# Vector engine's group loops in the expert block peeled, with matching bounds on two DMA-semaphore waits

A Trainium2 kernel in raw Bass, reviewed for correctness before it was run.

## The reference

~~~python
import numpy as np
import jax
import jax.numpy as jnp
def _softmax(x, axis=-1):
    return jax.nn.softmax(x, axis=axis)
def _gelu(x):
    return jax.nn.gelu(x, approximate=True)
def _silu(x):
    return jax.nn.silu(x)
def _sigmoid(x):
    return jax.nn.sigmoid(x)
def _layernorm(x, axis=-1, eps=1e-05):
    m = jnp.mean(x, axis=axis, keepdims=True)
    v = jnp.var(x, axis=axis, keepdims=True)
    return (x - m) / jnp.sqrt(v + eps)
def _scatter_add(tgt, idx, src, axis=0):
    return tgt.at[idx].add(src)
def _segment_sum(src, seg, n):
    return jax.ops.segment_sum(src, seg, n)
kernel_name = 'mk_xattn_ffn_d1_seqx_r8_1c924b'
def setup_inputs(seed: int=0):
    np.random.seed(seed)
    _w = jnp.asarray
    def _rec_inputs():
        import jax
        import jax.numpy as jnp
        _rk = jax.random.key(seed)
        x = 7.22e-05 + 1 * jax.random.normal(jax.random.fold_in(_rk, 1), (128, 64, 128), jnp.float32)
        _lenS = 64 - jax.random.randint(jax.random.fold_in(_rk, 7), (128,), 0, max(1, 64 // 4) + 1, jnp.int32)
        _lenS2 = 64 - jax.random.randint(jax.random.fold_in(_rk, 8), (128,), 0, max(1, 64 // 4) + 1, jnp.int32)
        _ctx_1024P = jax.random.normal(jax.random.fold_in(_rk, 11), (128, 16, 128), jnp.float32)
        _ctx_1024c = jax.random.dirichlet(jax.random.fold_in(_rk, 511), 0.3 * jnp.ones((16,), jnp.float32), (128, 64))
        _ctx_1024t = jnp.einsum('bsk,bkd->bsd', _ctx_1024c, _ctx_1024P)
        _ctx_1024t = _ctx_1024t * jax.lax.rsqrt(jnp.mean(jnp.square(_ctx_1024t)) + 1e-12) * 0.953939
        ctx_1024 = 4.13588e-05 + 0.999923 * (_ctx_1024t + 0.3 * jax.random.normal(jax.random.fold_in(_rk, 611), (128, 64, 128), jnp.float32))
        return (x, ctx_1024)
    x, ctx_1024 = _rec_inputs()
    def _L0_xattn_setup():
        import jax, jax.numpy as jnp
        import numpy as np
        D_MODEL = 128
        HEADS = 16
        D_HEAD = D_MODEL // HEADS
        SEQ = 256
        C = 2
        K_TOP = int(C * np.log(SEQ))
        key = jax.random.key(seed)
        ks = jax.random.split(key, 5)
        s = 0.02
        return {'Q': jax.random.normal(ks[0], (4, SEQ, D_MODEL), jnp.float32), 'K': jax.random.normal(ks[1], (4, SEQ, D_MODEL), jnp.float32), 'V': jax.random.normal(ks[2], (4, SEQ, D_MODEL), jnp.float32), 'Wq': jax.random.normal(ks[3], (D_MODEL, D_HEAD), jnp.float32) * s, 'bq': jnp.zeros((D_HEAD,), jnp.float32), 'Wout': jax.random.normal(ks[4], (HEADS * D_HEAD, D_MODEL), jnp.float32) * s, 'bout': jnp.zeros((D_MODEL,), jnp.float32)}
    _L0_xattn_all = _L0_xattn_setup()
    _L0_xattn_in = {k: v for k, v in _L0_xattn_all.items() if k in ('Wq', 'bq', 'Wout', 'bout')}
    del _L0_xattn_all
    def _L0_ffn_setup():
        import jax, jax.numpy as jnp
        import numpy as np
        DIM, HEADS, FFN, E = (128, 16, 512, 8)
        B, S = (2, 128)
        EPS = 1e-05
        def _ln(x, g, b):
            mu = jnp.mean(x, axis=-1, keepdims=True)
            var = jnp.mean((x - mu) ** 2, axis=-1, keepdims=True)
            return (x - mu) * jax.lax.rsqrt(var + EPS) * g + b
        key = jax.random.key(seed)
        ks = jax.random.split(key, 20)
        sd = 0.02
        d, f = (DIM, FFN)
        return {'x': jax.random.normal(ks[0], (B, S, d), jnp.float32), 'ln1_g': jnp.ones((d,), jnp.float32), 'ln1_b': jnp.zeros((d,), jnp.float32), 'Wqkv': jax.random.normal(ks[1], (d, 3 * d), jnp.float32) * sd, 'bqkv': jnp.zeros((3 * d,), jnp.float32), 'Wo': jax.random.normal(ks[2], (d, d), jnp.float32) * sd, 'bo': jnp.zeros((d,), jnp.float32), 'ln2_g': jnp.ones((d,), jnp.float32), 'ln2_b': jnp.zeros((d,), jnp.float32), 'gate_w': jax.random.normal(ks[3], (d, E), jnp.float32) * sd, 'W1': jax.random.normal(ks[4], (E, d, f), jnp.float32) * sd, 'b1': jnp.zeros((E, f), jnp.float32), 'W2': jax.random.normal(ks[5], (E, f, d), jnp.float32) * sd, 'b2': jnp.zeros((E, d), jnp.float32), 'rW1': jax.random.normal(ks[6], (d, f), jnp.float32) * sd, 'rb1': jnp.zeros((f,), jnp.float32), 'rW2': jax.random.normal(ks[7], (f, d), jnp.float32) * sd, 'rb2': jnp.zeros((d,), jnp.float32), 'coef_w': jax.random.normal(ks[8], (d, 2), jnp.float32) * sd, 'coef_b': jnp.zeros((2,), jnp.float32)}
    _L0_ffn_all = _L0_ffn_setup()
    _L0_ffn_in = {k: v for k, v in _L0_ffn_all.items() if k in ('ln1_g', 'ln1_b', 'Wqkv', 'bqkv', 'Wo', 'bo', 'ln2_g', 'ln2_b', 'gate_w', 'W1', 'b1', 'W2', 'b2', 'rW1', 'rb1', 'rW2', 'rb2', 'coef_w', 'coef_b')}
    del _L0_ffn_all
    return {'x': x, 'ctx_1024': ctx_1024, 'L0_xattn_Wq': _L0_xattn_in['Wq'], 'L0_xattn_bq': _L0_xattn_in['bq'], 'L0_xattn_Wout': _L0_xattn_in['Wout'], 'L0_xattn_bout': _L0_xattn_in['bout'], 'L0_ffn_ln1_g': _L0_ffn_in['ln1_g'], 'L0_ffn_ln1_b': _L0_ffn_in['ln1_b'], 'L0_ffn_Wqkv': _L0_ffn_in['Wqkv'], 'L0_ffn_bqkv': _L0_ffn_in['bqkv'], 'L0_ffn_Wo': _L0_ffn_in['Wo'], 'L0_ffn_bo': _L0_ffn_in['bo'], 'L0_ffn_ln2_g': _L0_ffn_in['ln2_g'], 'L0_ffn_ln2_b': _L0_ffn_in['ln2_b'], 'L0_ffn_gate_w': _L0_ffn_in['gate_w'], 'L0_ffn_W1': _L0_ffn_in['W1'], 'L0_ffn_b1': _L0_ffn_in['b1'], 'L0_ffn_W2': _L0_ffn_in['W2'], 'L0_ffn_b2': _L0_ffn_in['b2'], 'L0_ffn_rW1': _L0_ffn_in['rW1'], 'L0_ffn_rb1': _L0_ffn_in['rb1'], 'L0_ffn_rW2': _L0_ffn_in['rW2'], 'L0_ffn_rb2': _L0_ffn_in['rb2'], 'L0_ffn_coef_w': _L0_ffn_in['coef_w'], 'L0_ffn_coef_b': _L0_ffn_in['coef_b']}
def reference(x, ctx_1024, L0_xattn_Wq, L0_xattn_bq, L0_xattn_Wout, L0_xattn_bout, L0_ffn_ln1_g, L0_ffn_ln1_b, L0_ffn_Wqkv, L0_ffn_bqkv, L0_ffn_Wo, L0_ffn_bo, L0_ffn_ln2_g, L0_ffn_ln2_b, L0_ffn_gate_w, L0_ffn_W1, L0_ffn_b1, L0_ffn_W2, L0_ffn_b2, L0_ffn_rW1, L0_ffn_rb1, L0_ffn_rW2, L0_ffn_rb2, L0_ffn_coef_w, L0_ffn_coef_b):
    import jax
    import jax.numpy as jnp
    def _L0_xattn_ref(Q, K, V, Wq, bq, Wout, bout):
        import jax, jax.numpy as jnp
        import numpy as np
        D_MODEL = 128
        HEADS = 16
        D_HEAD = D_MODEL // HEADS
        SEQ = 256
        C = 2
        K_TOP = int(C * np.log(SEQ))
        B, L, _ = Q.shape
        q = (Q @ Wq + bq).transpose(0, 2, 1)
        k_ = (K @ Wq + bq).transpose(0, 2, 1)
        v = (V @ Wq + bq).transpose(0, 2, 1)
        Qf = jnp.fft.fft(q.astype(jnp.complex64))
        Kf = jnp.fft.fft(k_.astype(jnp.complex64))
        corr = jnp.real(jnp.fft.ifft(Qf * jnp.conj(Kf)))
        corr = corr.mean(axis=(0, 1))
        W_topk, I_topk = jax.lax.top_k(corr, K_TOP)
        W_topk = jax.nn.softmax(W_topk)
        def body(R, ws):
            w, shift = ws
            return (R + w * jnp.roll(v, -shift, axis=-1), None)
        R3, _ = jax.lax.scan(body, jnp.zeros_like(v), (W_topk, I_topk))
        R = jnp.broadcast_to(R3[:, None], (B, HEADS, D_HEAD, L)).reshape(B, L, HEADS * D_HEAD)
        return R @ Wout + bout
    def _L0_ffn_ref(x, ln1_g, ln1_b, Wqkv, bqkv, Wo, bo, ln2_g, ln2_b, gate_w, W1, b1, W2, b2, rW1, rb1, rW2, rb2, coef_w, coef_b):
        import jax, jax.numpy as jnp
        import numpy as np
        DIM, HEADS, FFN, E = (128, 16, 512, 8)
        B, S = (2, 128)
        EPS = 1e-05
        def _ln(x, g, b):
            mu = jnp.mean(x, axis=-1, keepdims=True)
            var = jnp.mean((x - mu) ** 2, axis=-1, keepdims=True)
            return (x - mu) * jax.lax.rsqrt(var + EPS) * g + b
        b, s, d = x.shape
        h, dh = (HEADS, d // HEADS)
        xn = _ln(x, ln1_g, ln1_b)
        qkv = xn @ Wqkv + bqkv
        q, k, v = jnp.split(qkv, 3, axis=-1)
        q = q.reshape(b, s, h, dh)
        k = k.reshape(b, s, h, dh)
        v = v.reshape(b, s, h, dh)
        scores = jnp.einsum('bqhd,bkhd->bhqk', q, k) / jnp.sqrt(jnp.float32(dh))
        attn = jax.nn.softmax(scores, axis=-1)
        ctx = jnp.einsum('bhqk,bkhd->bqhd', attn, v).reshape(b, s, d)
        x = x + ctx @ Wo + bo
        xn2 = _ln(x, ln2_g, ln2_b)
        xt = xn2.reshape(b * s, d)
        probs = jax.nn.softmax(xt @ gate_w, axis=-1)
        gate_val = jnp.max(probs, axis=-1, keepdims=True)
        expert_idx = jnp.argmax(probs, axis=-1)
        oh = jax.nn.one_hot(expert_idx, E, dtype=xt.dtype)
        xe = jnp.einsum('te,td->etd', oh, xt)
        he = jax.nn.gelu(jnp.einsum('etd,edf->etf', xe, W1) + b1[:, None, :], approximate=False)
        ye = jnp.einsum('etf,efd->etd', he, W2) + b2[:, None, :]
        moe_out = jnp.einsum('te,etd->td', oh, ye) * gate_val
        rm = jax.nn.gelu(xt @ rW1 + rb1, approximate=False) @ rW2 + rb2
        coef = jax.nn.softmax(xt @ coef_w + coef_b, axis=-1)
        ff = moe_out * coef[:, 0:1] + rm * coef[:, 1:2]
        return x + ff.reshape(b, s, d)
    x = x + _L0_xattn_ref(_layernorm(x, axis=-1), ctx_1024, ctx_1024, L0_xattn_Wq, L0_xattn_bq, L0_xattn_Wout, L0_xattn_bout)
    x = x + _L0_ffn_ref(_layernorm(x, axis=-1), L0_ffn_ln1_g, L0_ffn_ln1_b, L0_ffn_Wqkv, L0_ffn_bqkv, L0_ffn_Wo, L0_ffn_bo, L0_ffn_ln2_g, L0_ffn_ln2_b, L0_ffn_gate_w, L0_ffn_W1, L0_ffn_b1, L0_ffn_W2, L0_ffn_b2, L0_ffn_rW1, L0_ffn_rb1, L0_ffn_rW2, L0_ffn_rb2, L0_ffn_coef_w, L0_ffn_coef_b)
    return x
_drawn_inputs = setup_inputs
def setup_inputs(seed=0):
    import zlib
    import numpy as np
    out = dict(_drawn_inputs(seed))
    spreads = {'L0_xattn_bq': (0.0, 0.1),
     'L0_xattn_bout': (0.0, 0.1),
     'L0_ffn_ln1_g': (1.0, 0.6),
     'L0_ffn_ln1_b': (0.0, 0.8),
     'L0_ffn_bqkv': (0.0, 0.728),
     'L0_ffn_bo': (0.0, 0.1),
     'L0_ffn_ln2_g': (1.0, 0.6),
     'L0_ffn_ln2_b': (0.0, 0.8),
     'L0_ffn_b1': (0.0, 0.8),
     'L0_ffn_b2': (0.0, 0.8),
     'L0_ffn_rb1': (0.0, 0.8),
     'L0_ffn_rb2': (0.0, 0.889),
     'L0_ffn_coef_b': (0.0, 0.8)}
    factors = {'L0_ffn_Wqkv': 8.0,
     'L0_ffn_Wo': 4.627,
     'L0_ffn_gate_w': 8.0,
     'L0_ffn_W1': 8.0,
     'L0_ffn_W2': 8.0,
     'L0_ffn_rW1': 3.97,
     'L0_ffn_rW2': 3.623,
     'L0_ffn_coef_w': 8.0}
    for name, (base, spread) in spreads.items():
        noise = np.random.default_rng([zlib.crc32(name.encode()), seed]).standard_normal(out[name].shape)
        drawn = base * np.exp(spread * noise) if base else spread * noise
        out[name] = jnp.asarray(drawn.astype(out[name].dtype))
    for name, factor in factors.items():
        out[name] = (out[name] * factor).astype(out[name].dtype)
    return out
~~~

## The kernel before

This version passed the check below.

Parts that the change does not touch are left out, as marked.

~~~python
from contextlib import ExitStack
import concourse.bass as bass
from concourse import mybir
F32 = mybir.dt.float32
BF16 = mybir.dt.bfloat16
I32 = mybir.dt.int32
ALU = mybir.AluOpType
ACT = mybir.ActivationFunctionType
AX = mybir.AxisListType
P = 128
B, L, D = 128, 64, 128
NT = B * L // P
GT = 4
NG = NT // GT
GB = GT * P // L
DQ = 8
H, DH = 16, 8
E = 8
FF = 512
FC = FF // P
SLOTS = NT + E
K_TOP = 11
EPS = 1e-5
NEG = -3.0e38
W1W = FF + FC
C_G1, C_B1, C_G2, C_B2, C_BQ, C_BK, C_BV, C_RB1 = 0, 1, 2, 3, 4, 5, 6, 7
C_MQ = C_RB1 + FC
C_MK = C_MQ + 4
NCOL = C_MK + 2
def groups(eng, step, first, last, lo, hi):
    for g in range(first, lo):
        step(g, g % 2)
# ... lines 33 to 39 left out
def wait(eng, sem, count, most=NG):
# ... lines 41 to 44 left out
    eng.wait_ge(sem, count)
def nth(g, par, most=NG):
    if isinstance(g, int):
        g = min(g, most - 2 + par)
# ... lines 49 to 51 left out
def build(nc, a, out):
    ctx = ExitStack()
    with ctx:
        def sb(name, shape, dt=F32, scope=ctx):
            return scope.enter_context(nc.sbuf_tensor(name, shape, dt))
        def sem(name):
            return ctx.enter_context(nc.semaphore(name))
        bank = [ctx.enter_context(nc.psum_tensor(f"bank{i}", [P, 512], F32)) for i in range(6)]
        pair = ctx.enter_context(nc.psum_tensor("pair", [P, 2, 512], F32))
        corr_dram = nc.dram_tensor("corr_dram", [L, 2 * L], F32, kind="Internal").ap()
        shift_dram = nc.dram_tensor("shift_dram", [1, 2 * L], F32, kind="Internal").ap()
        xs_dram = nc.dram_tensor("xs_dram", [SLOTS * P, D], F32, kind="Internal").ap()
        ys_dram = nc.dram_tensor("ys_dram", [SLOTS * P, D], F32, kind="Internal").ap()
        xt_dram = nc.dram_tensor("xt_dram", [NG, P, GT * P], F32, kind="Internal").ap()
# ... lines 66 to 73 left out
        x2_dram = nc.dram_tensor("x2_dram", [B * L, D], F32, kind="Internal").ap()
        K = dict(x2_dram=x2_dram, nc=nc, a=a, out=out, sb=sb, sem=sem, bank=bank, pair=pair, cols=cols, ident=ident,
# ... lines 76 to 88 left out
def correlate(K, scope, vts, m2, cvec, wo):
# ... lines 90 to 117 left out
    NCONST = 7
# ... lines 119 to 121 left out
    with nc.Block() as block:
        @block.sync
        def _(sp):
            sp.dma_start(ident[:], a["ident"]).then_inc(s_const, 16)
            sp.dma_start(wq8[:], a["wq8"]).then_inc(s_const, 16)
            def load(g, par):
                if valid(g):
# ... lines 129 to 131 left out
                    sp.dma_start(xin[:, par], x_src[:, bass.ds(g * GT, GT), :]).then_inc(s_x[par], 16)
            groups(sp, load, 0, NG - 1, 2, NG)
        @block.gpsimd
        def _(pool):
# ... lines 136 to 143 left out
            def rstd(g, par):
                if valid(g + 1):
# ... lines 146 to 150 left out
                    pool.tensor_tensor(rs[:, o], ve[:, o], nhalf[:], ALU.pow).then_inc(p_rs, 1)
            groups(pool, rstd, -1, NG, 2, NG - 2)
        @block.vector
        def _(dve):
# ... lines 155 to 157 left out
            def step(g, par):
                o = 1 - par
                if valid(g + 1):
                    wait(dve, s_x[o], nth(g + 1, o), 16 * NG)
                    wait(dve, d_st, g)
                    for t in range(GT):
# ... lines 164 to 178 left out
                if valid(g - 1):
# ... lines 180 to 182 left out
                    nc.vector.tensor_tensor(
# ... lines 184 to 186 left out
                        ALU.add).then_inc(d_kq, 1)
            groups(dve, step, -1, NG, 2, NG - 2)
        @block.scalar
        def _(act):
            def step(g, par):
                if valid(g):
# ... lines 193 to 196 left out
                    nc.scalar.copy(xT[:, par], bank[2 + par][:]).then_inc(e_x, 1)
            groups(act, step, 0, NG - 1, 2, NG)
        @block.tensor
        def _(pe):
            pe.wait_ge(s_const, 32)
            pe.wait_ge(s_constp, 16 * NCONST)
            def step(g, par):
                if valid(g):
                    wait(pe, s_c[par], nth(g, par), 16 * NG)
                    wait(pe, e_c, g - 1)
                    for t in range(GT):
# ... lines 208 to 214 left out
                if valid(g - 1):
# ... lines 216 to 223 left out
                    last.then_inc(t_mm, 1)
            groups(pe, step, 0, NG, 2, NG)
    kT = sb("kT", [P, 4, P])
    qT = sb("qT", [P, 4, P])
# ... lines 228 to 330 left out
def attention(K, scope, vts, m2, cvec, wo):
# ... lines 332 to 381 left out
    s_c2, s_z = sem("s_c2"), sem("s_z")
    s_xi, s_xt, s_x2 = ([sem(f"{n}{i}") for i in range(2)] for n in ("s_xi", "s_xt", "s_x2"))
    x2_dst = K["x2_dram"].rearrange("(t p) d -> p t d", p=P)
    (t_a, t_b, t_q, t_k, t_v, t_o, t_b2, t_g, t_l) = (sem("t_" + n) for n in "a b q k v o b2 g l".split())
# ... lines 386 to 393 left out
    LO, HI = 4, NG - 2
    FIRST, LAST = -2, NG + 2
    x_src = a["x"].rearrange("(t p) d -> p t d", p=P)
    with nc.Block() as block:
        @block.sync
        def _(sp):
# ... lines 400 to 403 left out
            def step(g, par):
# ... lines 405 to 407 left out
                if valid(g + 2):
                    wait(sp, d_x2, g + 3)
                    sp.dma_start(x2_dst[:, bass.ds((g + 2) * GT, GT), :], x2[:, par]).then_inc(s_x2[par], 16)
                if valid(g - 2):
                    wait(sp, e_x2n, g - 1)
                    sp.dma_start(xt_dram[bass.ds(g - 2, 1)].rearrange("g p c -> p (g c)"),
                                 x2nT[:, par]).then_inc(s_xt[par], 16)
            groups(sp, step, -3, LAST, LO, NG - 4)
            for i in range(2):
                sp.wait_ge(s_xt[i], 8 * NG)
                sp.wait_ge(s_x2[i], 8 * NG)
            sp.wait_ge(d_c, 1)
            zdst = K["xs_dram"].rearrange("(t p) d -> p t d", p=P)
# ... lines 421 to 424 left out
        def _(pool):
# ... lines 426 to 429 left out
            def step(g, par):
                o = 1 - par
                if valid(g + 2):
                    wait(pool, s_xi[par], nth(g + 2, par), 16 * NG)
                    pool.tensor_tensor(xin[:, par], xin[:, par], bout_bc, ALU.add).then_inc(p_xb, 1)
                if valid(g - 1):
# ... lines 436 to 459 left out
                if valid(g - 1):
                    wait(pool, d_xh2, g)
                    pool.tensor_copy(xh2[:, bass.ds((g - 1) * GT, GT), :], xh2s[:, o]).then_inc(p_xh2, 1)
            groups(pool, step, FIRST, LAST, LO, HI)
        @block.scalar
        def _(act):
# ... lines 466 to 472 left out
            def step(g, par):
                o = 1 - par
                for t in range(GT):
                    T = g * GT + t
# ... lines 477 to 497 left out
                    if t == 3 and valid(g - 2):
                        wait(act, t_b2, g - 1)
                        wait(act, t_g, g - 3)
                        wait(act, s_xt[par], nth(g - 4, par), 16 * NG)
                        nc.scalar.activation(x2nT[:, par], g1[:], ACT.Identity,
                                             bias=cols[:, C_B2:C_B2 + 1],
# ... lines 504 to 519 left out
                            last = nc.scalar.activation(xh[:, par, i], x1[:, par, i], ACT.Copy,
                                                        scale=r2[:, par, i:i + 1])
                        last.then_inc(e_xh, 1)
                    if t == 3 and valid(g - 2):
                        wait(act, t_g, g - 1)
                        wait(act, t_l, g - 2)
                        nc.scalar.copy(lgT[:], g0[0:E + 2, :]).then_inc(e_lg, 1)
            groups(act, step, FIRST, LAST, LO, HI)
        @block.vector
        def _(dve):
            nc.vector.memset(zero[:], 0.0)
            nc.vector.memset(nhalf[:], -0.5)
            nc.vector.memset(eps[:], EPS)
            nc.vector.memset(vm[:], 0.0)
            for hp in range(4):
                nc.vector.tensor_tensor(bqm[:, hp:hp + 1], cols[:, C_BQ:C_BQ + 1],
                                        cols[:, C_MQ + hp:C_MQ + hp + 1], ALU.mult)
            for h2 in range(2):
                last = nc.vector.tensor_tensor(bqm[:, 4 + h2:5 + h2], cols[:, C_BK:C_BK + 1],
                                               cols[:, C_MK + h2:C_MK + h2 + 1], ALU.mult)
            last.then_inc(d_c, 1)
            dve.wait_ge(d_c, 1)
            def maxima(T, t):
                if valid(T + 2, NT):
                    q = t % 2
                    wait(dve, t_s, T + 3, NT)
                    for r in range(2):
                        last = nc.vector.tensor_reduce(mx[:, q, 8 * r:8 * r + 8],
                                                       sbank[r][:].rearrange("p (n k) -> p n k", k=L), AX.X, ALU.max)
                    last.then_inc(d_max, 1)
                    wait(dve, d_max, T + 3, NT)
                    wait(dve, t_m, T + 1, NT)
                    nc.vector.tensor_scalar(mhl[:, q, 0:16], mx[:, q], -1.0, None, ALU.mult).then_inc(d_mhi, 1)
                    wait(dve, d_mhi, T + 3, NT)
                    nc.vector.scalar_tensor_tensor(mhl[:, q, 16:32], mx[:, q], -1.0, mhl[:, q, 0:16],
                                                   ALU.mult, ALU.subtract).then_inc(d_mh, 1)
            def normalise(g, T, t, par):
                if valid(T, NT):
                    q = t % 2
                    wait(dve, t_pv, T + 1, NT)
                    nc.vector.reciprocal(rd[:, q], cd[:, P:2 * P]).then_inc(d_rd, 1)
                    wait(dve, d_rd, T + 1, NT)
                    if t == 0:
                        wait(dve, t_o, g - 1)
                    nc.vector.tensor_tensor(ctxT[:, par, t * P:(t + 1) * P], cd[:, 0:P], rd[:, q],
                                            ALU.mult).then_inc(d_ctx, 1)
            def step(g, par):
                o = 1 - par
                for t in range(GT):
                    T = g * GT + t
                    maxima(T, t)
                    if t == 0:
                        if valid(g + 1):
                            wait(dve, t_b, g + 2)
                            wait(dve, t_v, g)
                            nc.vector.tensor_scalar(xnT[:, o], g1[:], cols[:, C_G1:C_G1 + 1],
                                                    cols[:, C_B1:C_B1 + 1], ALU.mult, ALU.add).then_inc(d_xnT, 1)
                    if t == 1 and valid(g + 1):
                        wait(dve, e_qm, g + 2)
                        wait(dve, t_s, g * GT, NT)
                        nc.vector.tensor_copy(qmb[:, o].rearrange("p b h q -> p (b h q)"),
                                              qm[:, o].rearrange("p b h q -> p (b h q)"))
                        wait(dve, e_km, g + 2)
                        nc.vector.tensor_copy(kmb[:, o].rearrange("p b h k -> p (b h k)"),
                                              km[:, o].rearrange("p b h k -> p (b h k)")).then_inc(d_qb, 1)
                    if t == 2 and valid(g - 1):
                        wait(dve, t_o, g)
                        wait(dve, p_x3, g)
                        xg = x3[:, bass.ds((g - 1) * GT, GT), :]
                        nc.vector.tensor_tensor(xg, xg, g1[:].rearrange("p (t d) -> p t d", t=GT),
                                                ALU.add).then_inc(d_x3, 1)
                        wait(dve, d_x3, g)
                        settle(nc.vector, idle[:])
                        for i in range(GT):
                            last = nc.vector.bn_stats(st6b[:, i], x3[:, (g - 1) * GT + i, :])
                        last.then_inc(d_bsb, 1)
                        wait(dve, d_bsb, g)
                        settle(nc.vector, idle[:])
                        for i in range(GT):
                            last = nc.vector.bn_aggr(mvb[:, i], st6b[:, i])
                        last.then_inc(d_stb, 1)
                    normalise(g, T, t, par)
                    if t == 0 and valid(g - 3):
                        wait(dve, t_l, g - 2)
                        nc.vector.tensor_copy(logits[:, bass.ds((g - 3) * GT, GT), :],
                                              lps.rearrange("p (t e) -> p t e", t=GT)).then_inc(d_lg, 1)
                    if t == 1 and valid(g + 1):
                        wait(dve, t_v, g + 2)
                        wait(dve, t_pv, g * GT, NT)
                        for h2 in range(2):
                            rows = slice(h2 * L, (h2 + 1) * L)
                            dst = vm[rows, o].rearrange("p b r h (c e d) -> p (b r) (h c) (e d)", c=4, e=2)
                            last = nc.vector.tensor_copy(
                                dst[:, :, 0:16:5, h2 * DH:(h2 + 1) * DH],
                                g0[rows].rearrange("p (n h d) -> p n h d", h=4, d=DH))
                        last.then_inc(d_vm, 1)
                    if t == 2 and valid(g + 2):
                        wait(dve, t_a, g + 3)
                        wait(dve, p_xb, g + 3)
                        wait(dve, d_x1, g + 1)
                        wait(dve, s_x2[par], nth(g, par))
                        nc.vector.tensor_tensor(x2[:, par], g0[:].rearrange("p (t d) -> p t d", t=GT),
                                                xin[:, par], ALU.add).then_inc(d_x2, 1)
                        wait(dve, d_x2, g + 3)
                        for i in range(GT):
                            last = nc.vector.bn_stats(st6[:, i], x2[:, par, i])
                        last.then_inc(d_bs, 1)
                        wait(dve, d_bs, g + 3)
                        wait(dve, p_r, g + 1)
                        settle(nc.vector, idle[:])
                        for i in range(GT):
                            last = nc.vector.bn_aggr(mv[:, par, i], st6[:, i])
                        last.then_inc(d_st, 1)
                    if t == 3 and valid(g - 1):
                        wait(dve, p_rsb, g)
                        wait(dve, t_b2, g - 2)
                        wait(dve, p_xh2, g - 2)
                        for i in range(GT):
                            last = nc.vector.tensor_scalar(xh2s[:, o, i], x3[:, (g - 1) * GT + i, :],
                                                           mvb[:, i, 0:1], rsb[:, i:i + 1], ALU.subtract, ALU.mult)
                        last.then_inc(d_xh2, 1)
                    if t == 3 and valid(g + 2):
                        wait(dve, p_c, (g + 2) * 5 + 2, 5 * NG)
                        wait(dve, e_xh, g + 1)
                        wait(dve, p_x3, g + 1)
                        for i in range(GT):
                            last = nc.vector.tensor_scalar(x1[:, par, i], x2[:, par, i], mv[:, par, i, 0:1],
                                                           rs[:, par, i:i + 1], ALU.subtract, ALU.mult)
                        last.then_inc(d_x1, 1)
            groups(dve, step, FIRST, LAST, LO, HI)
        @block.tensor
        def _(pe):
            pe.wait_ge(s_c2, 16 * NC2)
            def scores_q(T, t, qpar):
                if valid(T + 2, NT):
                    wait(pe, d_max, T + 2, NT)
                    lb = (t + 2) % GT * 2
                    for b in range(2):
                        for hh in range(2):
                            for r in range(2):
                                rows = slice(r * L, (r + 1) * L)
                                c = (b * 2 + hh) * P
                                last = nc.tensor.matmul(
                                    sbank[r][:, c:c + P],
                                    qmb[rows, qpar, lb + b, 2 * hh:2 * hh + 2].rearrange("p h q -> p (h q)"),
                                    kmb[rows, qpar, lb + b].rearrange("p h k -> p (h k)"),
                                    start=True, stop=True)
                    last.then_inc(t_s, 1)
            def scores_k(T, t, kpar):
                if valid(T + 1, NT):
                    q = (t + 1) % 2
                    wait(pe, e_exp, T + 1, NT)
                    lb = (t + 1) % GT * 2
                    for b in range(2):
                        for r in range(2):
                            rows = slice(r * L, (r + 1) * L)
                            nc.tensor.matmul(
                                pair[:, r, b * 4 * L:(b + 1) * 4 * L],
                                km[rows, kpar, lb + b].rearrange("p h k -> p (h k)"),
                                qm[rows, kpar, lb + b].rearrange("p h q -> p (h q)"),
                                start=(b == 0), stop=False, skip_group_check=True)
                    wait(pe, e_mt, T + 2, NT)
                    for r in range(2):
                        for b in range(2):
                            for hh in range(2):
                                n = (r * 2 + b) * 2 + hh
                                c = (b * 2 + hh) * P
                                last = nc.tensor.matmul(pair[:, r, c:c + P], msel[:, n], mT[:, q],
                                                        start=False, stop=(b == 1 and hh == 1),
                                                        skip_group_check=True)
                    last.then_inc(t_st, 1)
            def weighted(g, T, t, par):
                if valid(T, NT):
                    q = t % 2
                    wait(pe, e_exp, T + 1, NT)
                    if t == 0:
                        wait(pe, d_vm, g + 1)
                    wait(pe, d_ctx, T, NT)
                    for den in range(2):
                        for b in range(2):
                            for hp in range(4):
                                for r in range(2):
                                    lhs = dmask[:, hp] if den else vm[:, par, t * 2 + b, r, hp]
                                    c = den * P + b * L
                                    last = nc.tensor.matmul(
                                        cd[r * L:(r + 1) * L, c:c + L], lhs,
                                        pt[:, q, r, b, hp * L:(hp + 1) * L], start=(hp == 0), stop=(hp == 3))
                    last.then_inc(t_pv, 1)
            def xpose_max(T, t):
                if valid(T + 2, NT):
                    q = t % 2
                    wait(pe, d_mh, T + 3, NT)
                    wait(pe, e_mt, T + 2, NT)
                    nc.tensor.transpose(mps[0:32, :], mhl[:, q], identb[:]).then_inc(t_m, 1)
            def step(g, par):
                o = 1 - par
                for t in range(GT):
                    T = g * GT + t
                    scores_k(T, t, par if t < 3 else o)
                    if t == 2 and valid(g + 1):
                        wait(pe, d_qb, g + 2)
# ... lines 721 to 774 left out
                    if t == 3 and valid(g - 2):
# ... lines 776 to 779 left out
                        nc.tensor.matmul(g0[0:E + 2, :], gc[:], x2nT[:, par],
                                         start=True, stop=True).then_inc(t_g, 1)
            groups(pe, step, FIRST, LAST, LO, HI)
def experts(K, scope):
    nc, a, out, bank, pair, cols, ident, ones = (K[n] for n in "nc a out bank pair cols ident ones".split())
# ... lines 785 to 800 left out
    NW = 9
# ... lines 802 to 911 left out
                link(nc.vector.tensor_scalar(eid[:], er[:], float(E - 1), None, ALU.min))
                link(nc.vector.tensor_tensor(tmp[:], bank[0][:].rearrange("p (t e) -> p t e", e=E),
                                             small[:, i + 2].unsqueeze(1).broadcast_to([P, NT, E]), ALU.add))
                link(nc.vector.tensor_tensor(tmp[:], tmp[:], oh[:], ALU.mult))
                link(nc.vector.tensor_reduce(r1[:], tmp[:], AX.X, ALU.add))
                nc.vector.tensor_copy(slot[:], r1[:]).then_inc(d_idx, 1)
                dve.wait_ge(d_idx, 1)
    hs = sb("hs", [P, 2, FC, GT * P])
    x2g = sb("x2g", [P, 2, GT, D])
    x2_v = K["x2_dram"].rearrange("(t p) d -> p t d", p=P)
    f_a = sem("f_a")
    tmp2 = sb("tmp2", [P, GT, D])
    xg = sb("xg", [P, 2, GT * P])
    xsl = sb("xsl", [P, 2, 2, D])
    xsT = sb("xsT", [P, 2, 2 * P])
    w1b = sb("w1b", [P, 2, W1W])
    hT = sb("hT", [P, 2, FC, P])
    ysb = sb("ysb", [P, 2, 2, D])
    gb = sb("gb", [P, 2, GT, D])
    rbank = bank[2]
    xbank = bank[3]
    s_sc = sem("s_sc")
    s_xr = [sem(f"s_xr{i}") for i in range(2)]
    s_xs, s_ys, s_g, s_out, s_xg = ([sem(f"{n}{i}") for i in range(2)] for n in "s_xs s_ys s_g s_out s_xg".split())
    f_l1, f_ge, f_l2, f_r, f_x3, f_fin = (sem("f_" + n) for n in "l1 ge l2 r x3 fin".split())
    x_tr, x_xt, x_w1, x_l1, x_ge, x_l2, x_y = (sem("x_" + n) for n in "tr xt w1 l1 ge l2 y".split())
    HALF = NG // 2
    NU = SLOTS // 2
    out_v = out.rearrange("(t p) d -> p t d", p=P)
    xs_v = xs_dram.rearrange("(t p) d -> p t d", p=P)
    ys_v = ys_dram.rearrange("(t p) d -> p t d", p=P)
    with nc.Block() as block:
        @block.sync
        def _(sp):
            sp.wait_ge(s_sc, 16 * NT)
            def step(u, par):
                if valid(u, NU):
                    wait(sp, x_tr, u - 1, NU)
                    sp.dma_start(xsl[:, par], xs_v[:, bass.ds(u * 2, 2), :]).then_inc(s_xs[par], 16)
                if valid(u - 2, NU):
                    wait(sp, x_y, 2 * (u - 1), SLOTS)
                    sp.dma_start(ys_v[:, bass.ds((u - 2) * 2, 2), :], ysb[:, par]).then_inc(s_ys[par], 16)
            groups(sp, step, 0, NU + 1, 2, NU)
            def store(g, par):
                wait(sp, f_fin, g + 1)
                sp.dma_start(out_v[:, bass.ds(g * GT, GT), :], gb[:, par]).then_inc(s_out[par], 16)
            groups(sp, store, 0, NG - 1, 2, NG)
            for i in range(2):
                sp.wait_ge(s_ys[i], 8 * NU)
                sp.wait_ge(s_out[i], 8 * NG)
        @block.gpsimd
        def _(pool):
            for T in range(NT):
                pool.indirect_dma_start(xs_dram, bass.IndirectOffsetOnAxis(ap=slot[:, T:T + 1], axis=0),
                                        xh2[:, T], None).then_inc(s_sc, 16)
            pool.wait_ge(s_sc, 16 * NT)
            for i in range(2):
                pool.wait_ge(s_ys[i], 8 * NU)
            for T in range(NT):
                g = T // GT
                if T % GT == 0:
                    wait(pool, s_out[g % 2], nth(g - 2, g % 2), 16 * NG)
                pool.indirect_dma_start(gb[:, g % 2, T % GT], None, ys_dram,
                                        bass.IndirectOffsetOnAxis(ap=slot[:, T:T + 1], axis=0)).then_inc(s_g[g % 2], 16)
        @block.scalar
        def _(act):
            def load(g, par):
                wait(act, f_l1, FC * (g - 1), FC * NG)
                act.dma_start(xg[:, par], xt_dram[bass.ds(g, 1)].rearrange("g p c -> p (g c)")).then_inc(s_xg[par], 16)
                wait(act, f_a, g - 1)
                act.dma_start(x2g[:, par], x2_v[:, bass.ds(g * GT, GT), :]).then_inc(s_xr[par], 16)
            def shared(lo, hi):
                load(lo, lo % 2)
                def step(g, par):
                    if not isinstance(g, int) or g + 1 < hi:
                        load(g + 1, 1 - par)
                    for j in range(FC):
                        wait(act, f_l2, g - 1)
                        wait(act, f_l1, FC * g + j + 1, FC * NG)
                        nc.scalar.activation(hs[:, par, j], bank[j % 2][:], ACT.Gelu,
                                             bias=cols[:, C_RB1 + j:C_RB1 + j + 1]).then_inc(f_ge, 1)
                groups(act, step, lo, hi - 1, lo + 2, hi - 2)
            shared(0, HALF)
            def step(u, par):
                for k in range(2):
                    v = u * 2 + k
                    wait(act, x_l1, v + 1, SLOTS)
                    wait(act, x_l2, v - 1, SLOTS)
                    for j in range(FC):
                        last = nc.scalar.activation(hT[:, k, j], pair[:, k, j * P:(j + 1) * P], ACT.Gelu,
                                                    bias=w1b[:, k, FF + j:FF + j + 1])
                    last.then_inc(x_ge, 1)
            groups(act, step, 0, NU - 1, 2, NU)
            shared(HALF, NG)
        @block.vector
        def _(dve):
            rb2_bc = rb2[:].unsqueeze(1).broadcast_to([P, GT, D])
            dve.wait_ge(s_w, 16 * NW)
            def shared(g, par):
                rows = x3[:, bass.ds(g * GT, GT), :]
                wait(dve, s_xr[par], nth(g, par))
                nc.vector.tensor_tensor(rows, rows, x2g[:, par], ALU.add).then_inc(f_a, 1)
                wait(dve, f_l2, g + 1)
                wait(dve, f_x3, g)
                nc.vector.tensor_tensor(tmp2[:], rbank[:].rearrange("p (t d) -> p t d", t=GT), rb2_bc,
                                        ALU.add).then_inc(f_r, 1)
                wait(dve, f_r, g + 1)
                wait(dve, f_a, g + 1)
                for i in range(GT):
                    T = g * GT + i
                    last = nc.vector.scalar_tensor_tensor(x3[:, T, :], tmp2[:, i], c1[:, bass.ds(T, 1)],
                                                          x3[:, T, :], ALU.mult, ALU.add)
                last.then_inc(f_x3, 1)
            def final(g, par):
                wait(dve, s_g[par], GT * nth(g, par), 16 * NT)
                wait(dve, f_x3, g + 1)
                for i in range(GT):
                    T = g * GT + i
                    last = nc.vector.scalar_tensor_tensor(gb[:, par, i], gb[:, par, i], c0g[:, bass.ds(T, 1)],
                                                          x3[:, T, :], ALU.mult, ALU.add)
                last.then_inc(f_fin, 1)
            groups(dve, shared, 0, HALF - 1, 0, HALF)
            def spread(u, par):
                wait(dve, x_tr, u + 1, NU)
                wait(dve, x_l1, 2 * (u - 1), SLOTS)
                nc.vector.tensor_scalar(xsT[:, par], xbank[:, 0:2 * P], cols[:, C_G2:C_G2 + 1],
                                        cols[:, C_B2:C_B2 + 1], ALU.mult, ALU.add).then_inc(x_xt, 1)
            def rows_out(v, pair_of_v, par, k):
                wait(dve, x_l2, v + 1, SLOTS)
                if k == 0:
                    wait(dve, s_ys[par], nth(pair_of_v - 2, par, NU), 16 * NU)
                nc.vector.tensor_copy(ysb[:, par, k], bank[4 + k][:, 0:D]).then_inc(x_y, 1)
            def step(u, par):
                if valid(u, NU):
                    spread(u, par)
                for k in range(2):
                    v = u * 2 + k
                    if valid(u, NU):
                        wait(dve, x_ge, v - 1, SLOTS)
                        e = dve.value_load(eid[0:1, bass.ds(v, 1)], min_val=0, max_val=E - 1)
                        nc.vector.tensor_copy(w1b[:, k], w1[:, e, :]).then_inc(x_w1, 1)
                    if valid(v - 1, SLOTS):
                        rows_out(v - 1, u - 1 + k, par if k else 1 - par, 1 - k)
            groups(dve, step, 0, NU, 2, NU)
            def tail(g, par):
                shared(g, par)
                final(g - HALF, par)
            groups(dve, tail, HALF, NG - 1, HALF, NG)
            groups(dve, final, HALF, NG - 1, HALF, NG)
        @block.tensor
        def _(pe):
            pe.wait_ge(s_w, 16 * NW)
            def shared(lo, hi):
                def step(g, par):
                    if not isinstance(g, int) or g < hi:
                        wait(pe, s_xg[par], nth(g, par), 16 * NG)
                        for j in range(FC):
                            wait(pe, f_ge, FC * g + j - 1, FC * NG)
                            nc.tensor.matmul(bank[j % 2][:], rw1[:, j * P:(j + 1) * P],
                                             xg[:, par],
                                             start=True, stop=True).then_inc(f_l1, 1)
                    if not isinstance(g, int) or g > lo:
                        wait(pe, f_ge, FC * g, FC * NG)
                        wait(pe, f_r, g - 1)
                        for i in range(GT):
                            for j in range(FC):
                                last = nc.tensor.matmul(rbank[:, i * P:(i + 1) * P],
                                                        hs[:, 1 - par, j, i * P:(i + 1) * P], rw2[:, j],
                                                        start=(j == 0), stop=(j == FC - 1))
                        last.then_inc(f_l2, 1)
                groups(pe, step, lo, hi, lo + 2, hi)
            shared(0, HALF)
            def turn(u, par):
                wait(pe, s_xs[par], nth(u, par, NU), 16 * NU)
                wait(pe, x_xt, u, NU)
                for k in range(2):
                    last = nc.tensor.transpose(xbank[:, k * P:(k + 1) * P], xsl[:, par, k], ident[:])
                last.then_inc(x_tr, 1)
            def layer2(v, k):
                wait(pe, x_ge, v + 1, SLOTS)
                wait(pe, x_y, v - 1, SLOTS)
                e = pe.value_load(eid[0:1, bass.ds(v, 1)], min_val=0, max_val=E - 1)
                y = bank[4 + k][:, 0:D]
                for j in range(FC):
                    nc.tensor.matmul(y, hT[:, k, j], w2[:, e, j * D:(j + 1) * D], start=(j == 0), stop=False)
                nc.tensor.matmul(y, one[0:1, :], b2[0:1, bass.ds(e * D, D)], start=False, stop=True).then_inc(x_l2, 1)
            def step(u, par):
                if isinstance(u, int) and u == 0:
                    turn(u, par)
                for k in range(2):
                    v = u * 2 + k
                    if valid(u, NU):
                        if k == 0:
                            wait(pe, x_xt, u + 1, NU)
                        wait(pe, x_w1, v + 1, SLOTS)
                        wait(pe, x_ge, v - 1, SLOTS)
                        for j in range(FC):
                            last = nc.tensor.matmul(pair[:, k, j * P:(j + 1) * P], w1b[:, k, j * P:(j + 1) * P],
                                                    xsT[:, par, k * P:(k + 1) * P], start=True, stop=True)
                        last.then_inc(x_l1, 1)
                    if k == 0 and valid(u + 1, NU):
                        turn(u + 1, 1 - par)
                    if valid(v - 1, SLOTS):
                        layer2(v - 1, 1 - k)
            groups(pe, step, 0, NU, 2, NU - 2)
            shared(HALF, NG)
_OUT = ((B, L, D), "float32")
def layouts(i):
    import ml_dtypes
    import numpy as np
    f = np.float32
    bf = ml_dtypes.bfloat16
    heads = np.arange(P) // DH
    rev = (L - np.arange(L)) % L
    mq = np.stack([((heads % 8) // 2 == hp) / np.sqrt(DH) for hp in range(4)], 1).astype(f)
    mk = np.stack([heads % 2 == h2 for h2 in range(2)], 1).astype(f)
    wqkv, bqkv = i["L0_ffn_Wqkv"], i["L0_ffn_bqkv"]
    msel = np.zeros((32, 8, 2, L), bf)
    for n in range(8):
        for h2 in range(2):
            msel[2 * n + h2, n, h2] = 1
            msel[16 + 2 * n + h2, n, h2] = 1
    sel = np.zeros((16, DQ, 2, 16, 4), f)
    for r in range(4):
        for p in range(2):
            sel[np.arange(16), 2 * r + p, p, np.arange(16), r] = 1
    dmask = np.zeros((2, L, 4, 4, 2, DH), f)
    for hp in range(4):
        for h2 in range(2):
            dmask[h2, :, hp, hp, h2] = 1
    w1 = i["L0_ffn_W1"].transpose(1, 0, 2)
    b1 = i["L0_ffn_b1"].reshape(E, FC, P).transpose(2, 0, 1)
    return {
        "x": i["x"].reshape(B * L, D),
        "ctx": i["ctx_1024"].reshape(B * L, D),
        "wq8": i["L0_xattn_Wq"],
        "bq8": i["L0_xattn_bq"].reshape(1, DQ),
        "wout_rev": np.concatenate([i["L0_xattn_Wout"][rev], i["L0_xattn_Wout"][L + rev]], 0),
        "bout": i["L0_xattn_bout"].reshape(1, D),
        "cols": np.concatenate([np.stack([i["L0_ffn_ln1_g"], i["L0_ffn_ln1_b"], i["L0_ffn_ln2_g"],
                                          i["L0_ffn_ln2_b"], bqkv[0:D], bqkv[D:2 * D], bqkv[2 * D:]], 1),
                                i["L0_ffn_rb1"].reshape(FC, P).T, mq, mk], 1),
        "wqk": wqkv[:, 0:2 * D],
        "wv": wqkv[:, 2 * D:].reshape(D, 8, 2, DH).transpose(0, 2, 1, 3).reshape(D, 2, L),
        "wo": i["L0_ffn_Wo"],
        "bo": i["L0_ffn_bo"].reshape(1, D),
        "gc": np.concatenate([i["L0_ffn_gate_w"], i["L0_ffn_coef_w"]], 1),
        "coef_b": i["L0_ffn_coef_b"].reshape(1, 2),
# ... lines 1160 to 1176 left out
def kernel(**inputs):
# ... lines 1178 to 1182 left out
    aps = {n: nc.dram_tensor(f"in_{n}", v.shape, mybir.dt.from_np(v.dtype), kind="ExternalInput").ap()
           for n, v in arrays.items()}
    out = nc.dram_tensor("out_0", (B * L, D), F32, kind="ExternalOutput").ap()
# ... lines 1186 to 1189 left out
~~~

## The change

The Vector engine's shared-FFN loop and its tail loop now emit their first two groups as straight code and run the remaining groups in the hardware loop, as the other engines already do. Groups emitted with a Python integer index go through the cap inside `wait`. So the two waits on per-parity DMA semaphores, `s_xr` and `s_x2`, get the cap `16 * NG`, which suits counts that rise by 16 per transfer. The arithmetic and the order of work on each engine stay the same.

~~~diff
--- before.py
+++ after.py
@@ -616,9 +616,9 @@
                     if t == 2 and valid(g + 2):
                         wait(dve, t_a, g + 3)
                         wait(dve, p_xb, g + 3)
                         wait(dve, d_x1, g + 1)
-                        wait(dve, s_x2[par], nth(g, par))
+                        wait(dve, s_x2[par], nth(g, par), 16 * NG)
                         nc.vector.tensor_tensor(x2[:, par], g0[:].rearrange("p (t d) -> p t d", t=GT),
                                                 xin[:, par], ALU.add).then_inc(d_x2, 1)
                         wait(dve, d_x2, g + 3)
                         for i in range(GT):
@@ -1008,9 +1008,9 @@
             rb2_bc = rb2[:].unsqueeze(1).broadcast_to([P, GT, D])
             dve.wait_ge(s_w, 16 * NW)
             def shared(g, par):
                 rows = x3[:, bass.ds(g * GT, GT), :]
-                wait(dve, s_xr[par], nth(g, par))
+                wait(dve, s_xr[par], nth(g, par), 16 * NG)
                 nc.vector.tensor_tensor(rows, rows, x2g[:, par], ALU.add).then_inc(f_a, 1)
                 wait(dve, f_l2, g + 1)
                 wait(dve, f_x3, g)
                 nc.vector.tensor_tensor(tmp2[:], rbank[:].rearrange("p (t d) -> p t d", t=GT), rb2_bc,
@@ -1029,9 +1029,9 @@
                     T = g * GT + i
                     last = nc.vector.scalar_tensor_tensor(gb[:, par, i], gb[:, par, i], c0g[:, bass.ds(T, 1)],
                                                           x3[:, T, :], ALU.mult, ALU.add)
                 last.then_inc(f_fin, 1)
-            groups(dve, shared, 0, HALF - 1, 0, HALF)
+            groups(dve, shared, 0, HALF - 1, 2, HALF)
             def spread(u, par):
                 wait(dve, x_tr, u + 1, NU)
                 wait(dve, x_l1, 2 * (u - 1), SLOTS)
                 nc.vector.tensor_scalar(xsT[:, par], xbank[:, 0:2 * P], cols[:, C_G2:C_G2 + 1],
@@ -1055,9 +1055,9 @@
             groups(dve, step, 0, NU, 2, NU)
             def tail(g, par):
                 shared(g, par)
                 final(g - HALF, par)
-            groups(dve, tail, HALF, NG - 1, HALF, NG)
+            groups(dve, tail, HALF, NG - 1, HALF + 2, NG)
             groups(dve, final, HALF, NG - 1, HALF, NG)
         @block.tensor
         def _(pe):
             pe.wait_ge(s_w, 16 * NW)
~~~

## The check

The check is the build for the chip, then a run in the instruction-level simulator with its race detector on. The run must end, and the outputs must be finite and agree with the reference within bounds. The ways it can end:

A. it passes
B. a data race: two accesses to the same memory (SBUF, PSUM or DRAM) that nothing orders, a PSUM bank conflict among them
C. a semaphore race: a wait that different increments can meet, or an increment or clear that is not ordered with a wait and can change what the wait sees
D. deadlock or hang: instructions wait on each other for ever, whether the build finds the cycle, the simulator stops, or the run times out
E. NaN or inf turns up in an output or on the way
F. wrong values: finite, but they differ from the reference by more than the check allows
G. a read of memory that was never written or still holds another tile's data, or an access out of bounds
H. the build refuses the kernel: no space, an operand or instruction that the hardware rules do not allow, or a check of the builder such as low-precision accumulation
I. the chip stops the program with an error

## The review, before the run

Sizes: NT = 64, GT = 4, NG = 16, HALF = 8. The bodies of `wait`, `nth` and `valid` are partly left out. Their uses imply three things: `nth(g, par)` is 8·(g − par) + 16, an integer count is capped at `most`, and a non-positive integer count is skipped. Register counts are not capped.

**Cap on `s_xr` (the riskiest place).** ACT increments `s_xr[par]` by 16 per `x2g` load, one load per group.
- Static groups 0 and 1 wait for 16.
- Static groups 8 and 9 wait for 80, the fifth load on each parity.
- Under the old default cap of NG = 16, the peeled groups 8 and 9 would have waited for only 16 and read a stale `x2g`. The new cap of 256 leaves 80 intact.
- The total per parity is 8·16 = 128, so no wait exceeds what arrives.

**Which increments can meet the `s_xr` wait.** The next load on the same parity is held by `wait(act, f_a, g - 1)`. Load 2 needs `f_a` ≥ 1, which follows the Vector engine's read of group 0. Load 10 needs `f_a` ≥ 9, which follows the read of group 8. Each count therefore identifies one transfer, and `x2g` is not overwritten while being read.

**Cap on `s_x2`.** In `attention`, static g runs −2..3 under `valid(g + 2)`.
- The counts are 0, 0, 16, 16, 32, 32. The last two used to be capped at 16.
- Step g writes group g+2 over group g in `x2[:, par]`, so store g must have landed. Store 2 is the second on parity 0, so 32 is the exact count.
- No wait cycle follows. SP issues store 2 in its step 0 after `wait(sp, d_x2, g + 3)` = 3, and the Vector engine raises that in its own step 0. It waits for 32 only in step 2.
- No `x2nT` store precedes store 2 on SP, because `valid(g - 2)` is false there.
- Loop trips g = 4..13 already used the uncapped formula, so steady state is unchanged.

**Loop coverage.** `groups(dve, shared, 0, HALF - 1, 2, HALF)` emits 0 and 1 statically and then loops over 2..7. The tail emits 8 and 9 and then loops over 10..15. Both starts are even, both spans are 6, and `g % 2` matches the loop's parity. No group is lost or repeated, so `f_a`, `f_r` and `f_x3` still reach 16, and `f_fin` reaches 16 with the closing `final` loop.

**Other waits in the peeled code.**
- `f_l2`, `f_r` and `f_a` wait for g+1 and `f_x3` waits for g. The largest is 10, below the default cap of 16.
- At g = 0 the skipped `f_x3` wait was a wait for 0, so nothing is lost.
- `final(0)` and `final(1)` wait for `GT * nth` = 64 on `s_g[par]` under cap 16·NT = 1024, which is four gathers of 16. Gathers for group 2 wait for `s_out[0]`, which depends on `f_fin`, so 64 is unambiguous.

**Deadlock across engines.** The Vector engine's program order is the same as before.
- PE produces `f_l2` = 1 in its step 1, after ACT's four GELUs of group 0. ACT's load of group 1 needs only `f_a` ≥ 0.
- `final(0)` still sits after `shared(8)`. It needs the gathers, which need all of `s_ys`, and the expert loop has already finished producing those rows.

**Buffers.** `tmp2` is guarded by `f_x3` before rewriting and by `f_r` before reading. `rbank` is guarded on PE by `wait(pe, f_r, g - 1)`. `gb` passes from gather to `final` through `s_g`, to the store through `f_fin`, and back through `s_out`. All are unchanged.

**Static operands.** `bass.ds(int, n)` and `x3[:, int, :]` are already built in the peeled attention steps. `c1[:, bass.ds(T, 1)]` with an integer is an ordinary [P, 1] fp32 operand starting at partition 0. All operands of the peeled instructions start at partition 0.

**Numerics.** The operations, dtypes and order are identical, so values cannot change.

The least trusted place is the cap on `s_xr` for groups 8 and 9. It is closed by `nth(8, 0)` = 80 against a cap of 256 and exactly five loads.

Chances: A 94%, B 1.5%, C 1%, D 1.5%, E 0.2%, F 0.8%, G 0.4%, H 0.5%, I 0.1%.

Forecast: A.

## The result

The version passed the check.

## An earlier try

An earlier version of this change failed with a data race:

~~~text
RaceCondition: Single-core race (core 0)
READ(x2g) without proper synchronization with prior op WRITE(x2g) that updates s_xr0 to 80, but this READ only waited on s_xr0 >= 64. The prior op is SDMA packets on HWDGE queue of Activation (qActDynamicHW) engines 0,1,2,3,4,5,6,7,8,9,10,11,12,13,14,15 (#17 on engine 0).
Prior Instruction I-5782 : ACT DMACopy wait:S[f_a]>=7 out=[dt.float32@x2g_set:[[1024, 128], [128, 4], [1, 128]]] in=[dt.float32@x2_dram_set+524288:[[128, 128], [16384, 4], [1, 128]]] queue=qActDynamicHW mode=Copy oob_is_err=True cce_op=AluOpType.bypass single_packet=False ant_dge_precooked=True  update:S[s_xr0]+=16
Current Instruction I-6301 : DVE TensorTensor wait:S[s_xr0]>=16 out=[dt.float32@x3_set+4096:[[8192, 128], [1, 512]]] in=[dt.float32@x3_set+4096:[[8192, 128], [1, 512]], dt.float32@x2g_set:[[1024, 128], [1, 512]]] op=AluOpType.add  update:S[f_a]++1
~~~

From that version to this one:

~~~diff
--- before.py
+++ after.py
@@ -611,19 +611,19 @@
                             dst = vm[rows, o].rearrange("p b r h (c e d) -> p (b r) (h c) (e d)", c=4, e=2)
                             last = nc.vector.tensor_copy(
                                 dst[:, :, 0:16:5, h2 * DH:(h2 + 1) * DH],
                                 g0[rows].rearrange("p (n h d) -> p n h d", h=4, d=DH))
                         last.then_inc(d_vm, 1)
                     if t == 2 and valid(g + 2):
                         wait(dve, t_a, g + 3)
                         wait(dve, p_xb, g + 3)
                         wait(dve, d_x1, g + 1)
-                        wait(dve, s_x2[par], nth(g, par))
+                        wait(dve, s_x2[par], nth(g, par), 16 * NG)
                         nc.vector.tensor_tensor(x2[:, par], g0[:].rearrange("p (t d) -> p t d", t=GT),
                                                 xin[:, par], ALU.add).then_inc(d_x2, 1)
                         wait(dve, d_x2, g + 3)
                         for i in range(GT):
                             last = nc.vector.bn_stats(st6[:, i], x2[:, par, i])
                         last.then_inc(d_bs, 1)
                         wait(dve, d_bs, g + 3)
                         wait(dve, p_r, g + 1)
                         settle(nc.vector, idle[:])
@@ -1003,19 +1003,19 @@
                     last.then_inc(x_ge, 1)
             groups(act, step, 0, NU - 1, 2, NU)
             shared(HALF, NG)
         @block.vector
         def _(dve):
             rb2_bc = rb2[:].unsqueeze(1).broadcast_to([P, GT, D])
             dve.wait_ge(s_w, 16 * NW)
             def shared(g, par):
                 rows = x3[:, bass.ds(g * GT, GT), :]
-                wait(dve, s_xr[par], nth(g, par))
+                wait(dve, s_xr[par], nth(g, par), 16 * NG)
                 nc.vector.tensor_tensor(rows, rows, x2g[:, par], ALU.add).then_inc(f_a, 1)
                 wait(dve, f_l2, g + 1)
                 wait(dve, f_x3, g)
                 nc.vector.tensor_tensor(tmp2[:], rbank[:].rearrange("p (t d) -> p t d", t=GT), rb2_bc,
                                         ALU.add).then_inc(f_r, 1)
                 wait(dve, f_r, g + 1)
                 wait(dve, f_a, g + 1)
                 for i in range(GT):
                     T = g * GT + i
~~~

## Which parts matter

Each of these was run through the same check:

- the change without its part at lines 620 to 620 (from `wait(dve, s_x2[par], nth(g, par))`) of the kernel before: passed the check
- the change without its part at lines 1012 to 1012 (from `wait(dve, s_xr[par], nth(g, par))`) of the kernel before: failed with a data race ("RaceCondition: Single-core race (core 0) / READ(x2g) without proper synchronization with prior op WRITE(x2g) that updates s_xr0 to 80, but this READ only waited on s_xr0 >= 64. The prior op is SDMA packets on HWDGE queue of Activation (qActDynamicHW) engines 0,1,2,3,4,5,6,7,8,9,10,11,12,13,14,15 (#17 on engine 0). / Prior Instruction I-5782 : ACT DMACopy wait:S[f_a]>=7 out=[dt.float32@x2g_set:[[1024, 128], [128, 4], [1, 128]]] in=[dt.float32@x2_dram_set+524288:[[128, 128], [16384, 4], [1, 128]]] queue=qActDynamicHW mode=Copy oob_is_err=True cce_op=AluOpT")
- the change without its part at lines 1033 to 1033 (from `groups(dve, shared, 0, HALF - 1, 0, HALF)`) of the kernel before: passed the check

## Why

The version passes. The run with one part left out and the earlier try both point to one line.

**The `x2g` wait for groups 8 and 9.** ACT loads `x2g[:, par]` and raises `s_xr[par]` by 16. The Vector engine adds it into `x3` after `wait(dve, s_xr[par], nth(g, par), 16 * NG)`. Group 8 is the fifth load on parity 0, after groups 0, 2, 4 and 6, so its count is 80.

The tail now starts its loop at `HALF + 2`. By `for g in range(first, lo):`, groups 8 and 9 are emitted with Python integers. `wait` has the default `most=NG`, which is 16, so without the new argument an integer count of 80 shrinks to 16.

The earlier try shows this. The reader carries `wait:S[s_xr0]>=16` and works on `x3_set+4096`. One group is 4·128 = 512 elements of an `x3` row, so that offset is group 8. The prior write reads `x2_dram_set+524288`; at 16384 elements per tile that is tile 32, again group 8. It raises `s_xr0` to 80 and waits for `S[f_a]>=7`, which is `wait(act, f_a, g - 1)` at g = 8.

The message says the read was ordered only to 64. That is the count for group 6, which probably came from an earlier wait in the register loop. If so, register counts are not capped. Leaving out only the cap on `s_xr` fails with the same report.

**Why the cap cannot ask too much.** The counts on one parity end at 8·16 = 128, below 256, so the cap never binds. The reverse direction is held by `f_a`: load 10 reuses slot 0 and needs `f_a` ≥ 9, which comes after group 8's read. With at most one load in flight per parity semaphore, 80 can only mean load 8.

**The first shared loop.** Peeling groups 0 and 1 is harmless either way. Both wait for exactly 16, which the old default cap also gave. The run with `groups(dve, shared, 0, HALF - 1, 0, HALF)` restored passed, so this part is not needed for correctness. The tail's peel is what made the cap on `s_xr` necessary. A run without the tail's peel is not shown, but the kernel before had none and passed.

**The `s_x2` wait.** Static steps 2 and 3 in `attention` should wait for 32 and, under the default cap, waited for 16. Yet the kernel before and the run without this part both passed. The cap makes the wait exact, but the check does not depend on it.

Some other chain must satisfy the detector. One candidate is the input load for the same group. The Vector engine waits on `p_xb`, which follows `s_xi`, probably raised by a load that SP issues. If that load is issued after the store on SP's queue, the Trainium skill's DMA page says that, within one queue of one SDMA engine, a later descriptor's completion implies that an earlier one has finished reading. A store reads `x2`, so that would cover the reuse if both transfers are split over the same SDMA engines. The lines that issue the load are left out, so this is not settled.

**The rest of the tail.** `final(0)` and `final(1)` wait for 64 on `s_g[par]` under a cap of `16 * NT`, so they keep their full counts. The `f_` waits in the peeled code stay at 10 or below and are untouched by the default cap. A peel of odd length, which would need the loop's parity to follow, was not run.

## On a chip

No run on a chip is shown. The Trainium skill's DMA page warns that two transfers in flight on one semaphore can fill each other's counts; the code avoids this for `s_xr` by holding the next load on a parity with `wait(act, f_a, g - 1)`. Timing and behaviour on silicon remain open.

## The review in hindsight

The forecast was right, and the deciding step was this: "Under the old default cap of NG = 16, the peeled groups 8 and 9 would have waited for only 16 and read a stale `x2g`." The earlier try confirms it for group 8, with a wait of 16 against a write that reaches 80. The race report shows the missing order, though no run shows a wrong value.

The review also closed the other direction, by noting that the total per parity is 128, so that no wait exceeds what arrives, and by following `f_a` to show that one load per parity is in flight. It named this place as the one to trust least, which is where the runs separate pass from fail.

One point was stated more strongly than the evidence allows. For `s_x2` the review says "store g must have landed" and gives 32 as the exact count. Overwriting `x2` needs the store's read to be finished, and the kernel before passed with the shorter wait of 16. So the count is exact, but the check does not require it.

## What to carry to other kernels

When loop trips are peeled into straight code, look for helpers that treat a Python integer differently from a loop register, such as a cap or a skip. Recompute each wait in the peeled trips against the unit of its semaphore: a cap in groups can be too small for a semaphore that rises by 16 per transfer. Peeled trips in the middle of a sequence carry larger counts than the first ones, so a cap that is harmless for groups 0 and 1 can break groups 8 and 9.
